# A change to a kernel

A Trainium2 kernel in raw Bass. Each change is traced through the code before it is run; then its result is given, and at the end why.

## The inputs

From the reference program:

~~~python
kernel_name = 'mk_cond_seq_d4_seqx_r4_dba1d1'
~~~

The reference program's inputs, by name, type and shape:

~~~text
x: float32 [16, 256, 256]
cond_1024: float32 [16, 256]
L0_cond_ln_g: float32 [256]
L0_cond_ln_b: float32 [256]
L0_cond_W1: float32 [256, 256]
L0_cond_b1: float32 [256]
L0_cond_W2: float32 [256, 8192]
L0_cond_b2: float32 [8192]
L1_cond_adaln_mamba_w: float32 [256, 768]
L1_cond_adaln_mamba_b: float32 [768]
L1_cond_adaln_mlp_w: float32 [256, 768]
L1_cond_adaln_mlp_b: float32 [768]
L1_cond_mlp_w1: float32 [256, 512]
L1_cond_mlp_w2: float32 [256, 512]
L1_cond_mlp_w3: float32 [512, 256]
L1_cond_fwd_in_w: float32 [256, 1024]
L1_cond_fwd_xproj_w: float32 [512, 640]
L1_cond_fwd_dt_bias: float32 [512]
L1_cond_fwd_A_log: float32 [512, 64]
L1_cond_fwd_D: float32 [512]
L1_cond_fwd_out_w: float32 [512, 256]
L1_cond_bwd_in_w: float32 [256, 1024]
L1_cond_bwd_xproj_w: float32 [512, 640]
L1_cond_bwd_dt_bias: float32 [512]
L1_cond_bwd_A_log: float32 [512, 64]
L1_cond_bwd_D: float32 [512]
L1_cond_bwd_out_w: float32 [512, 256]
L2_cond_W_mod: float32 [256, 1536]
L2_cond_b_mod: float32 [1536]
L2_cond_W_qkv: float32 [256, 3072]
L2_cond_W_out: float32 [1024, 256]
L2_cond_b_out: float32 [256]
L2_cond_W1: float32 [256, 1024]
L2_cond_b1: float32 [1024]
L2_cond_W2: float32 [1024, 256]
L2_cond_b2: float32 [256]
L3_cond_Wqkv: float32 [256, 768]
L3_cond_bqkv: float32 [768]
L3_cond_Wproj: float32 [256, 256]
L3_cond_bproj: float32 [256]
L3_cond_W1: float32 [256, 1024]
L3_cond_b1: float32 [1024]
L3_cond_W2: float32 [1024, 256]
L3_cond_b2: float32 [256]
L3_cond_Wt: float32 [256, 1536]
L3_cond_bt: float32 [1536]
L3_cond_g1: float32 [256]
L3_cond_be1: float32 [256]
L3_cond_g2: float32 [256]
L3_cond_be2: float32 [256]
~~~

## The kernel

This version passes the check below. Parts that the changes do not touch are left out, as marked.

~~~python
import numpy as np
from contextlib import ExitStack
import concourse.bass as bass
from concourse import mybir
F32 = mybir.dt.float32
BF16 = mybir.dt.bfloat16
ALU = mybir.AluOpType
ACT = mybir.ActivationFunctionType
AX = mybir.AxisListType
P = 128
NB, T, D = 16, 256, 256
PAIR = 2
UNITS = NB // PAIR
N = PAIR * T
FC = D // P
# ... lines 16 to 26 left out
H = 16
DH2, DH3 = 64, 16
PADH = 32
MLP = 1024
VEC = {}
def _columns():
    at = 0
# ... lines 34 to 38 left out
        VEC[name] = (at, at + n)
        at += n
    return at
NVEC = _columns()
MOD = {n: 2 * k for k, n in enumerate(
    ("m_sh", "m_sc", "m_g", "p_sh", "p_sc", "p_g",
     "a2_sh", "a2_sc", "a2_g", "f2_sh", "f2_sc", "f2_g",
     "a3_sh", "a3_sc", "a3_g", "f3_sh", "f3_sc", "f3_g"))}
NMOD = 36
def wait(eng, sem, value):
    if isinstance(value, int) and value <= 0:
        return
    eng.wait_ge(sem, value)
def release(nc, sems):
    nc.clear_and_free_semaphores(sems)
    nc.all_engine_barrier()
def over_units(eng, body, count=UNITS):
    body(0)
    with eng.Fori(1, count) as i:
        body(i)
def conditioning(nc, ctx, io, keep, scratch):
    sems = []
    with ExitStack() as c:
        def sb(name, shape, dt=F32):
            return c.enter_context(nc.sbuf_tensor(name, shape, dt))
        def sem(name):
            sems.append(nc.alloc_semaphore(name="c_" + name))
            return sems[-1]
        vec, mod, wa = keep["vec"], keep["mod"], keep["wa"]
        cond = sb("cond", [P, FC, NB])
        ones = sb("c_ones", [P, P])
        w1 = sb("w1", [P, FC, D])
# ... lines 71 to 74 left out
        xc = sb("c_xc", [P, FC, NB])
        sq = sb("c_sq", [P, FC, NB])
        rstd = sb("c_rstd", [P, NB])
        xn = sb("c_xn", [P, FC, NB])
        hn = sb("c_hn", [P, FC, NB])
        hid = sb("c_hid", [P, FC, NB])
# ... lines 81 to 87 left out
        ps = c.enter_context(nc.psum_tensor("c_ps", [P, 4, 512], F32))
# ... lines 89 to 91 left out
            sem(n) for n in ("ones", "mean", "xc", "sq", "var", "rstd", "xn", "hn"))
        ln_done, hid_mm, hid_done, sil_done, wa_mm, bb_mm, bb_done, mod_mm, mod_done = (
            sem(n) for n in ("ln", "hidmm", "hid", "sil", "wamm", "bbmm", "bb", "modmm", "mod"))
# ... lines 95 to 247 left out
    sems = []
    with ExitStack() as c:
        def sb(name, shape, dt=F32):
            return c.enter_context(nc.sbuf_tensor("p_" + name, shape, dt))
        def sem(name):
            sems.append(nc.alloc_semaphore(name="p_" + name))
            return sems[-1]
        vec, mod, wa = keep["vec"], keep["mod"], keep["wa"]
        ones = sb("ones", [P, P])
        ident = sb("ident", [P, P])
# ... lines 258 to 265 left out
        xc = sb("xc", [P, FC, N])
        sq = sb("sq", [P, FC, N])
        rstd = sb("rstd", [P, N])
# ... lines 269 to 343 left out
            def _(pool):
                pool.memset(ident[:], 0.0).then_inc(s["z1"], 1)
                pool.wait_ge(s["z1"], 1)
                pool.affine_select(out=ident[:], in_=ident[:], compare_op=ALU.not_equal, fill=1.0, base=0,
                                   pattern=[[-1, P]], channel_multiplier=1).then_inc(s["const"], 1)
                def unit(i):
                    for r in range(2):
                        k = 2 * i + r
                        wait(pool, s["dt_done"], k + 1)
                        wait(pool, s["xs_done"], k + 1)
                        wait(pool, s["ut_mm"], k)
                        pool.tensor_tensor(u[:], dt_[:], xs[:], ALU.mult).then_inc(s["u_done"], 1)
                over_units(pool, unit)
# ... lines 357 to 529 left out
                    dve.tensor_copy(keep["mb"][:], mod[:, :, bass.ds(PAIR * i, PAIR)].rearrange("p m b -> p b m")
                                    ).then_inc(s["vec_b"], 1)
# ... lines 532 to 622 left out
def scan(nc, ctx, io, keep, scratch):
# ... lines 624 to 628 left out
    RING = 6
    HB = 3
# ... lines 631 to 635 left out
    sems = []
    with ExitStack() as c:
        def sb(name, shape, dt=F32):
            return c.enter_context(nc.sbuf_tensor("s_" + name, shape, dt))
        def sem(name):
            sems.append(nc.alloc_semaphore(name="s_" + name))
            return sems[-1]
# ... lines 643 to 652 left out
        ident = sb("ident", [P, P])
# ... lines 654 to 657 left out
        py = [c.enter_context(nc.psum_tensor(f"s_py{e}", [P, 512], F32)) for e in range(2)]
# ... lines 659 to 923 left out
class Jobs:
    def __init__(self, jobs, ring, base=0, start=None):
        self.start = start or {"mm": 0, "v": 0, "a": 0}
        self.names = [n for n, _, _ in jobs]
        self.reader = [e for _, e, _ in jobs]
        self.ring, self.base, self.count = ring, base, len(jobs)
        assert self.count % ring == 0
        self.per = {e: sum(n for _, r, n in jobs if r == e) for e in "va"}
        self.upto = [sum(n for _, r, n in jobs[:k + 1] if r == e) for k, (_, e, _) in enumerate(jobs)]
    def bank(self, name):
        return self.base + self.names.index(name) % self.ring
    def made(self, i, name):
        return self.start["mm"] + i * self.count + self.names.index(name) + 1
    def taken(self, i, name):
        k = self.names.index(name)
        return self.start[self.reader[k]] + i * self.per[self.reader[k]] + self.upto[k]
    def before(self, i, name):
        k = self.names.index(name) - self.ring
        at = i if k >= 0 else i - 1
        return self.reader[k], self.start[self.reader[k]] + at * self.per[self.reader[k]] + self.upto[k]
def finish_scan(nc, ctx, io, keep, scratch):
    sems = []
    with ExitStack() as c:
        def sb(name, shape, dt=F32):
            return c.enter_context(nc.sbuf_tensor("f_" + name, shape, dt))
        def sem(name):
            sems.append(nc.alloc_semaphore(name="f_" + name))
            return sems[-1]
        mod, mb = keep["mod"], keep["mb"]
        HC = 2 * D // P
        ow = sb("ow", [P, 2, IC, D])
        w1, w2 = sb("w1", [P, FC, 2 * D]), sb("w2", [P, FC, 2 * D])
        w3 = sb("w3", [P, HC, D])
        ones = sb("ones", [P, P])
# ... lines 958 to 962 left out
        x2, xc, sq, h, xo = (sb(n, [P, FC, N]) for n in ("x2", "xc", "sq", "h", "xo"))
        rstd = sb("rstd", [P, N])
        gate, prod = sb("gate", [P, HC, N]), sb("prod", [P, HC, N])
        ps = c.enter_context(nc.psum_tensor("f_ps", [P, 8, 512], F32))
        jobs = Jobs([("po0", "v", 2), ("po1", "v", 2), ("mean", "v", 1), ("var", "a", 1)]
                    + [(f"{w}{m}", e, 1) for m in range(HC) for w, e in (("g", "a"), ("l", "v"))]
                    + [("out0", "v", 2), ("out1", "v", 2)], 7)
# ... lines 970 to 974 left out
        with nc.Block() as block:
            @block.sync
            def _(sp):
# ... lines 978 to 981 left out
                def unit(i):
# ... lines 983 to 1001 left out
            def _(pe):
                pe.wait_ge(s["w_in"], 80)
                pe.wait_ge(s["ones"], 1)
                def unit(i):
# ... lines 1006 to 1040 left out
            def _(act):
                def unit(i):
                    wait(act, s["xn_done"], i)
                    wait(act, s["taken_v"], jobs.taken(i, "mean"))
                    act.activation(sq[:], xc[:], ACT.Square).then_inc(s["sq_done"], 1)
                    wait(act, s["mm"], jobs.made(i, "var"))
                    act.activation(rstd[:], ps[:, jobs.bank("var"), :], ACT.Ln, bias=keep["eps"][:]
                                   ).then_inc(s["taken_a"], 1)
                    wait(act, s["taken_a"], jobs.taken(i, "var"))
                    act.activation(rstd[:], rstd[:], ACT.Exp, scale=-0.5).then_inc(s["rstd_done"], 1)
                    for m in range(HC):
                        wait(act, s["mm"], jobs.made(i, f"g{m}"))
                        act.activation(gate[:, m, :], ps[:, jobs.bank(f"g{m}"), :], ACT.Silu).then_inc(s["taken_a"], 1)
                over_units(act, unit)
            @block.vector
            def _(dve):
                dve.memset(ones[:], 1.0 / D).then_inc(s["ones"], 1)
                def unit(i):
# ... lines 1059 to 1072 left out
                    for m in range(FC):
                        wait(dve, s["mm"], jobs.made(i, f"po{m}"))
                        for b in range(PAIR):
                            cols = slice(b * T, (b + 1) * T)
                            ch = MOD["m_g"] + m
# ... lines 1078 to 1082 left out
                    dve.tensor_tensor(xc[:], x2[:], ps[:, jobs.bank("mean"), None, :].to_broadcast([P, FC, N]),
                                      ALU.subtract).then_inc(s["taken_v"], 1)
# ... lines 1085 to 1088 left out
                    for m in range(FC):
                        for b in range(PAIR):
                            cols = slice(b * T, (b + 1) * T)
                            sc, sh = MOD["p_sc"] + m, MOD["p_sh"] + m
# ... lines 1093 to 1100 left out
                    for m in range(FC):
                        wait(dve, s["mm"], jobs.made(i, f"out{m}"))
                        for b in range(PAIR):
                            cols = slice(b * T, (b + 1) * T)
                            ch = MOD["p_g"] + m
# ... lines 1106 to 1110 left out
def transformer(nc, ctx, io, keep, scratch, layer, x_from, x_to):
    HR, dh = (DH2, DH2) if layer == 2 else (PADH, DH3)
    HT = P // HR
    MT = H // HT
    VW = H * HR
    VB = VW // 512
    HEADS = PAIR * H
    TILES = PAIR * MT
    MC = MLP // P
    SCALE = dh ** -0.5
    RING = 4
    NORM, TURN, PV = 2, 3, 4
    sems = []
    with ExitStack() as c:
        def sb(name, shape, dt=F32):
            return c.enter_context(nc.sbuf_tensor(f"t{layer}_" + name, shape, dt))
        def sem(name):
            sems.append(nc.alloc_semaphore(name=f"t{layer}_" + name))
            return sems[-1]
        vec, mod, mb = keep["vec"], keep["mod"], keep["mb"]
        wqkv = sb("wqkv", [P, FC, 3 * VW])
        wo = sb("wo", [P, MT, D])
        w1 = sb("w1", [P, FC, MLP])
        w2 = sb("w2", [P, MC, D])
        ones, ident = sb("ones", [P, P]), sb("ident", [P, P])
        x, x2, xc, h, xo = (sb(n, [P, FC, N]) for n in ("x", "x2", "xc", "h", "xo"))
        sq = h
        tmp = sb("tmp", [P, N])
        rstd = sb("rstd", [P, N])
        kf = sb("k", [P, MT, N])
        qf = sb("q", [P, MT, N]) if layer == 2 else sb("q", [P, MT, HT, N])
        vt = sb("v", [P, N // P, VW])
        o = sb("o", [P, MT, N])
        hid = qf if MT == MC else sb("hid", [P, MC, N])
        prob = [sb(f"prob{e}", [P, 2, T]) for e in range(RING)]
        probt = [sb(f"probt{e}", [P, 2, T]) for e in range(2)]
        nmax = [sb(f"nmax{e}", [P, 2]) for e in range(RING)]
        rsum = [sb(f"rsum{e}", [P, 2]) for e in range(RING)]
        rinv = [sb(f"rinv{e}", [P, 2]) for e in range(RING)]
        ps = c.enter_context(nc.psum_tensor(f"t{layer}_ps", [P, 8, 512], F32))
        jobs = Jobs([(f"{w}{m}", "v", 1) for w in "qk" for m in range(MT)]
                    + [(f"v{t}_{m}", "a", 1) for t in range(N // P) for m in range(VB)]
                    + [("proj0", "v", 2), ("proj1", "v", 2), ("mean2", "v", 1), ("var2", "a", 1)]
                    + [(f"f{m}", "a", 1) for m in range(MC)]
                    + [("mean1", "v", 1), ("out0", "v", 2), ("var1", "a", 1), ("out1", "v", 2)], 2, base=6,
                    start={"mm": 2, "v": 1, "a": 1})
        s = {n: sem(n) for n in ("w_in ones ident zero x_in vec_b vec_n mm taken_v taken_a sq ln rstd xn h s_mm max exp recip "
                                 "norm t_mm pt pv o_done x2_done xo_done x_out").split()}
        mbn = sb("mbn", [P, PAIR, NMOD])
        steps = {1: ("mean1", "var1", f"a{layer}"), 2: ("mean2", "var2", f"f{layer}")}
        bo, b1, b2 = (VEC[f"{n}{layer}"][0] for n in ("bo", "b1", "b2"))
        BEFORE = -1
        before = {"mean1": (7, 1), "var1": (6, 2)}
        def bank(name, i=0):
            return ps[:, before[name][0] if i is BEFORE else jobs.bank(name), :]
        def made(i, name):
            return before[name][1] if i is BEFORE else jobs.made(i, name)
        def taken(i, name):
            return 1 if i is BEFORE else jobs.taken(i, name)
        with nc.Block() as block:
            @block.sync
            def _(sp):
                for dst, name in ((wqkv, f"Wqkv{layer}"), (wo, f"Wo{layer}"), (w1, f"W1{layer}"), (w2, f"W2{layer}")):
                    sp.dma_start(dst[:], io[name].rearrange("(c p) m -> p c m", p=P)).then_inc(s["w_in"], 16)
                sp.dma_start(x[:], x_from[0]).then_inc(s["x_in"], 16)
                def unit(i):
                    wait(sp, s["x2_done"], 2 * i + 2)
                    sp.dma_start(x[:], x_from[(i + 1) % UNITS]).then_inc(s["x_in"], 16)
                    wait(sp, s["xo_done"], 2 * i + 2)
                    sp.dma_start(x_to[i], xo[:]).then_inc(s["x_out"], 16)
                over_units(sp, unit)
                sp.wait_ge(s["x_in"], 16 * (UNITS + 1))
                sp.wait_ge(s["x_out"], 16 * UNITS)
            @block.gpsimd
            def _(pool):
                pool.memset(ident[:], 0.0).then_inc(s["ident"], 1)
                pool.wait_ge(s["ident"], 1)
                pool.affine_select(out=ident[:], in_=ident[:], compare_op=ALU.not_equal, fill=1.0, base=0,
                                   pattern=[[-1, P]], channel_multiplier=1).then_inc(s["ident"], 1)
            @block.tensor
            def _(pe):
                def linear(i, name, pairs):
                    e, value = jobs.before(i, name)
                    wait(pe, s["taken_" + e], value)
                    for k, (w, v) in enumerate(pairs):
                        mm = pe.matmul(bank(name), w, v, start=(k == 0), stop=(k == len(pairs) - 1))
                    mm.then_inc(s["mm"], 1)
                def scores(i, n):
                    wait(pe, s["exp"], i * HEADS + n - 1)
                    b, tile, lo = n // H, (n % H) // HT, HR * (n % HT)
                    for e in range(2):
                        cols = slice(b * T + e * P, b * T + (e + 1) * P)
                        if layer == 2:
                            q, k = qf[lo:lo + HR, tile, cols], kf[lo:lo + HR, tile, b * T:(b + 1) * T]
                        else:
                            q, k = qf[:, tile, n % HT, cols], kf[:, tile, b * T:(b + 1) * T]
                        mm = pe.matmul(ps[:, n % 2, e * T:(e + 1) * T], q, k, start=True, stop=True)
                    mm.then_inc(s["s_mm"], 1)
# ... lines 1209 to 1216 left out
                def values(i, n):
                    wait(pe, s["pt"], i * HEADS + n + 1)
                    b, tile, lo = n // H, n // HT, HR * (n % HT)
                    if n % HT == 0:
                        wait(pe, s["o_done"], i * TILES + tile - 1)
                    for kb in range(2):
                        mm = pe.matmul(ps[lo:lo + HR, 4 + tile % 2, 0:T],
                                       vt[:, 2 * b + kb, (n % H) * HR:(n % H + 1) * HR],
                                       probt[n % 2][:, kb, :], start=(kb == 0), stop=(kb == 1))
                    mm.then_inc(s["pv"], 1)
                pe.wait_ge(s["w_in"], 64)
                pe.wait_ge(s["ones"], 1)
                pe.wait_ge(s["ident"], 2)
                pe.wait_ge(s["x_in"], 16)
                for name, v in (("mean1", x), ("var1", sq)):
                    if name == "var1":
                        pe.wait_ge(s["sq"], 1)
# ... lines 1234 to 1236 left out
                def unit(i):
# ... lines 1238 to 1247 left out
                    wait(pe, s["taken_v"], jobs.taken(i, f"k{MT - 1}"))
                    wait(pe, s["taken_a"], jobs.taken(i, f"v{N // P - 1}_{VB - 1}"))
# ... lines 1250 to 1256 left out
                    wait(pe, s["o_done"], TILES * (i + 1))
                    for m in range(FC):
                        linear(i, f"proj{m}", [(wo[:, k, m * P:(m + 1) * P], o[:, k, :]) for k in range(MT)])
                    wait(pe, s["x2_done"], 2 * i + 2)
                    linear(i, "mean2", [(ones[:], x2[:, k, :]) for k in range(FC)])
                    wait(pe, s["sq"], 2 * i + 2)
# ... lines 1263 to 1266 left out
                    wait(pe, s["taken_a"], jobs.taken(i, f"f{MC - 1}"))
                    wait(pe, s["x_in"], 16 * (i + 2))
                    linear(i, "mean1", [(ones[:], x[:, k, :]) for k in range(FC)])
                    linear(i, "out0", [(w2[:, k, 0:P], hid[:, k, :]) for k in range(MC)])
                    wait(pe, s["sq"], 2 * i + 3)
# ... lines 1272 to 1275 left out
            def _(act):
                def norm(i, g):
                    mean, var, _ = steps[g]
                    wait(act, s["taken_v"], taken(i, mean))
                    wait(act, s["mm"], made(i, mean))
                    act.activation(sq[:], xc[:], ACT.Square).then_inc(s["sq"], 1)
                    wait(act, s["mm"], made(i, var))
                    act.activation(rstd[:], bank(var, i), ACT.Ln, bias=keep["eps"][:]).then_inc(s["taken_a"], 1)
                    wait(act, s["taken_a"], taken(i, var))
                    act.activation(rstd[:], rstd[:], ACT.Exp, scale=-0.5).then_inc(s["rstd"], 1)
                norm(BEFORE, 1)
                def unit(i):
                    for t in range(N // P):
                        for m in range(VB):
                            wait(act, s["mm"], jobs.made(i, f"v{t}_{m}"))
                            act.copy(vt[:, t, m * 512:(m + 1) * 512], bank(f"v{t}_{m}")).then_inc(s["taken_a"], 1)
                    for n in range(HEADS + TURN):
                        if n < HEADS:
                            at = n % RING
                            wait(act, s["max"], i * HEADS + n + 1)
                            wait(act, s["t_mm"], i * HEADS + n + 1 - RING)
                            for e in range(2):
                                op = act.activation(prob[at][:, e, :], ps[:, n % 2, e * T:(e + 1) * T], ACT.Exp,
                                                    bias=nmax[at][:, e:e + 1], accum_out=rsum[at][:, e:e + 1])
                            op.then_inc(s["exp"], 1)
                        if n >= TURN:
                            m = n - TURN
                            wait(act, s["t_mm"], i * HEADS + m + 1)
                            wait(act, s["pv"], i * HEADS + m - 1)
# ... lines 1305 to 1307 left out
                    for m in range(MC):
                        wait(act, s["mm"], jobs.made(i, f"f{m}"))
                        act.activation(hid[:, m, :], bank(f"f{m}"), ACT.Gelu, bias=vec[:, b1 + m:b1 + m + 1]
                                       ).then_inc(s["taken_a"], 1)
# ... lines 1312 to 1314 left out
            def _(dve):
                def centre(i, g, source):
                    mean = steps[g][0]
                    wait(dve, s["mm"], made(i, mean))
                    dve.tensor_tensor(xc[:], source[:], bank(mean, i)[:, None, :].to_broadcast([P, FC, N]),
                                      ALU.subtract).then_inc(s["taken_v"], 1)
                def scale(i, g, n, vectors):
                    mean, _, name = steps[g]
                    wait(dve, s["rstd"], n)
                    wait(dve, s["taken_v"], taken(i, mean))
                    dve.tensor_tensor(xc[:], xc[:], rstd[:, None, :].to_broadcast([P, FC, N]), ALU.mult
                                      ).then_inc(s["xn"], 1)
                    wait(dve, s["xn"], n)
                    for m in range(FC):
                        for b in range(PAIR):
                            cols = slice(b * T, (b + 1) * T)
                            sc, sh = MOD[name + "_sc"] + m, MOD[name + "_sh"] + m
                            dve.tensor_scalar(h[:, m, cols], xc[:, m, cols], vectors[:, b, sc:sc + 1],
                                              vectors[:, b, sh:sh + 1], ALU.mult, ALU.add).then_inc(s["h"], 1)
                def residual(i, g, what, m, bias, dst, source, done):
                    wait(dve, s["mm"], jobs.made(i, f"{what}{m}"))
                    wait(dve, s[done], 2 * i + m)
                    for b in range(PAIR):
                        cols = slice(b * T, (b + 1) * T)
                        ch = MOD[steps[g][2] + "_g"] + m
                        dve.tensor_scalar(tmp[:, cols], ps[:, jobs.bank(f"{what}{m}"), cols],
                                          vec[:, bias + m:bias + m + 1], mb[:, b, ch:ch + 1],
                                          ALU.add, ALU.mult).then_inc(s["taken_v"], 1)
                    wait(dve, s["taken_v"], jobs.taken(i, f"{what}{m}"))
                    dve.tensor_tensor(dst[:, m, :], tmp[:], source[:, m, :], ALU.add).then_inc(s[done], 1)
                if layer == 3:
                    dve.memset(qf[:], 0.0).then_inc(s["zero"], 1)
                    dve.wait_ge(s["zero"], 1)
                dve.memset(ones[:], 1.0 / D).then_inc(s["ones"], 1)
                dve.tensor_copy(mbn[:], mod[:, :, 0:PAIR].rearrange("p m b -> p b m")).then_inc(s["vec_n"], 1)
                dve.wait_ge(s["x_in"], 16)
                centre(BEFORE, 1, x)
                dve.wait_ge(s["vec_n"], 1)
                scale(BEFORE, 1, 1, mbn)
                def unit(i):
                    wait(dve, s["xo_done"], 2 * i)
                    dve.tensor_copy(mb[:], mod[:, :, bass.ds(PAIR * i, PAIR)].rearrange("p m b -> p b m")
                                    ).then_inc(s["vec_b"], 1)
                    wait(dve, s["h"], 8 * i + 4)
                    dve.tensor_copy(mbn[:], mod[:, :, bass.ds(PAIR * ((i + 1) % UNITS), PAIR)].rearrange("p m b -> p b m")
                                    ).then_inc(s["vec_n"], 1)
                    wait(dve, s["vec_b"], i + 1)
                    for w, dst in (("q", qf), ("k", kf)):
                        for m in range(MT):
                            name = f"{w}{m}"
                            wait(dve, s["mm"], jobs.made(i, name))
                            factor = SCALE if w == "q" else 1.0
                            at = VEC[f"b{w}3"][0] + m
                            if layer == 3 and w == "q":
                                for g in range(HT):
                                    lo, hi = HR * g, HR * (g + 1)
                                    op = dve.tensor_scalar(dst[lo:hi, m, g, :], ps[lo:hi, jobs.bank(name), :],
                                                           vec[lo:hi, at:at + 1], factor, ALU.add, ALU.mult)
                            elif layer == 3:
                                op = dve.tensor_scalar(dst[:, m, :], bank(name), vec[:, at:at + 1], factor,
                                                       ALU.add, ALU.mult)
                            else:
                                op = dve.tensor_scalar(dst[:, m, :], bank(name), factor, None, ALU.mult)
                            op.then_inc(s["taken_v"], 1)
                    for n in range(HEADS + PV + 1):
                        if NORM <= n < HEADS + NORM:
                            m = n - NORM
                            wait(dve, s["exp"], i * HEADS + m + 1)
                            at = m % RING
                            dve.reciprocal(rinv[at][:], rsum[at][:]).then_inc(s["recip"], 1)
                            wait(dve, s["recip"], i * HEADS + m + 1)
                            for e in range(2):
                                op = dve.tensor_scalar(prob[at][:, e, :], prob[at][:, e, :],
                                                       rinv[at][:, e:e + 1], None, ALU.mult)
                            op.then_inc(s["norm"], 1)
                        if n < HEADS:
                            wait(dve, s["s_mm"], i * HEADS + n + 1)
                            wait(dve, s["exp"], i * HEADS + n + 1 - RING)
                            dve.tensor_reduce(nmax[n % RING][:], ps[:, n % 2, :].rearrange("p (a t) -> p a t", t=T),
                                              axis=AX.X, op=ALU.max, negate=True).then_inc(s["max"], 1)
                        m = n - PV - 1
                        if 0 <= m < HEADS and m % HT == HT - 1:
                            tile = m // HT
                            wait(dve, s["pv"], i * HEADS + m + 1)
                            wait(dve, s["mm"], jobs.made(i, "proj1") - jobs.count)
                            b, col = tile // MT, tile % MT
                            out, src = o[:, col, b * T:(b + 1) * T], ps[:, 4 + tile % 2, 0:T]
                            if layer == 3:
                                at = VEC["bv3"][0] + col
                                op = dve.tensor_scalar(out, src, vec[:, at:at + 1], None, ALU.add)
                            else:
                                op = dve.tensor_copy(out, src)
                            op.then_inc(s["o_done"], 1)
                    for m in range(FC):
                        residual(i, 1, "proj", m, bo, x2, x, "x2_done")
                    wait(dve, s["x2_done"], 2 * i + 2)
                    centre(i, 2, x2)
                    scale(i, 2, 2 * i + 2, mb)
                    wait(dve, s["x_in"], 16 * (i + 2))
                    wait(dve, s["h"], 8 * i + 8)
                    centre(i, 1, x)
                    wait(dve, s["x_out"], 16 * i)
                    residual(i, 2, "out", 0, b2, xo, x2, "xo_done")
                    wait(dve, s["vec_n"], i + 2)
                    scale(i, 1, 2 * i + 3, mbn)
# ... lines 1420 to 1429 stand in the diff
    d3 = dram("D3", [2, IC, UNITS, PARTS, PAIR, T // TS, P, TS], BF16)
    u3 = dram("U3", [2, IC, UNITS, PARTS, PAIR, TC, P, P], BF16)
    b3 = dram("B3", [2, UNITS, PARTS, PARTS, PAIR, TC, P, PAIR * S], BF16)
    c2 = dram("C2", [2, UNITS, P, T, PAIR])
    y = dram("Y", [2, IC, UNITS, P, PAIR, T])
    scratch = {
        "A3": dram("A3", [2 * IC, PARTS, PARTS, PAIR, P, PAIR * S], BF16),
        "BB": dram("BB", [2, RANK, NB, D]),
        "X1": dram("X1", [UNITS, P, FC, N]), "X2": dram("X2", [UNITS, P, FC, N]),
        "X4": dram("X4", [UNITS, P, FC, N]),
        "SZ": dram("SZ", [2, UNITS, P, IC, N]), "SK": dram("SK", [2, UNITS, P, IC, N]),
        "D3": d3, "U3": u3, "B3": b3, "C2": c2, "Y": y,
        "D3f": d3.rearrange("r m i j b c d t -> (r m i) j b c d t"),
        "U3f": u3.rearrange("r m i j b c t d -> (r m i) j b c t d"),
        "B3f": b3.rearrange("r n i j b c t f -> (r n) i j b c t f"),
        "C2f": c2.rearrange("r i p t b -> (r i) p t b"),
        "Yf": y.rearrange("r m i p b t -> (r m i) p b t"),
    }
    with ExitStack() as ctx:
        def sb(name, shape, dt=F32):
            return ctx.enter_context(nc.sbuf_tensor(name, shape, dt))
        keep = {"vec": sb("vec", [P, NVEC]), "mod": sb("mod", [P, NMOD, NB]), "wa": sb("wa", [P, 32, NB]),
                "eps": sb("eps", [P, 1]), "mb": sb("mb", [P, PAIR, NMOD]),
                "wab": sb("wab", [P, PAIR, 2, RANK, FC])}
        conditioning(nc, ctx, io, keep, scratch)
        prepare(nc, ctx, io, keep, scratch)
        scan(nc, ctx, io, keep, scratch)
        finish(nc, ctx, io, keep, scratch, out)
def columns(v):
    return v.reshape(-1, P).T
def padded(v):
    v = v.reshape(v.shape[:-1] + (H, DH3))
    out = np.zeros(v.shape[:-1] + (PADH,), v.dtype)
    out[..., :DH3] = v
    return out.reshape(v.shape[:-2] + (H * PADH,))
def layout(a):
    def b2(q):
        w = q.reshape(q.shape[:-1] + (4, D, RANK))
        w = np.swapaxes(w, -1, -2)
        return (np.ascontiguousarray(w[..., 0::2, :, :]).reshape(q.shape[:-1] + (4096,)),
                np.ascontiguousarray(w[..., 1::2, :, :]).reshape(q.shape[:-1] + (4096,)))
    w2a, w2b = b2(a["L0_cond_W2"])
    b2a, b2b = b2(a["L0_cond_b2"])
    bq, bk, bv = (padded(v) for v in np.split(a["L3_cond_bqkv"], 3))
    wq, wk, wv = (padded(v) for v in np.split(a["L3_cond_Wqkv"], 3, axis=1))
    vecs = {"ln_g": a["L0_cond_ln_g"], "ln_b": a["L0_cond_ln_b"], "l0b1": a["L0_cond_b1"], "l0b2a": b2a,
            "mod_b": np.concatenate([a["L1_cond_adaln_mamba_b"], a["L1_cond_adaln_mlp_b"],
                                     a["L2_cond_b_mod"], a["L3_cond_bt"]]),
            "g1": a["L3_cond_g1"], "be1": a["L3_cond_be1"], "g2": a["L3_cond_g2"], "be2": a["L3_cond_be2"],
            "dtb0": a["L1_cond_fwd_dt_bias"], "dtb1": a["L1_cond_bwd_dt_bias"],
            "D0": a["L1_cond_fwd_D"], "D1": a["L1_cond_bwd_D"],
            "bo2": a["L2_cond_b_out"], "b12": a["L2_cond_b1"], "b22": a["L2_cond_b2"],
            "bq3": bq, "bk3": bk, "bv3": bv, "bo3": a["L3_cond_bproj"], "b13": a["L3_cond_b1"],
            "b23": a["L3_cond_b2"]}
    return {
        "vecs": np.concatenate([columns(vecs[n]) for n in VEC], axis=1),
# ... lines 1486 to 1499 left out
def kernel(**inputs):
# ... lines 1501 to 1505 left out
    io = {n[3:]: nc.dram_tensor(n, v.shape, mybir.dt.from_np(v.dtype), kind="ExternalInput").ap()
# ... lines 1507 to 1512 left out
~~~

## The check

Each version is built for the chip and then run in the instruction-level simulator with its race detector on. The run must end, and the outputs must be finite and agree with the reference within bounds. A version can fail by a data race, a semaphore race, a deadlock, NaN or inf, wrong values, a read of memory that it has not written, or a refusal by the build. The simulator fills memory that was never written with NaN and refuses most reads of bytes that still belong to an earlier tile.

## Change 1, to the kernel above

~~~diff
--- before.py
+++ after.py
@@ -1420,10 +1420,346 @@
                     residual(i, 2, "out", 1, b2, xo, x2, "xo_done")
                 over_units(dve, unit)
     release(nc, sems)
+def transformer3(nc, ctx, io, keep, scratch, x_from, x_to):
+    layer = 3
+    HR, dh = PADH, DH3
+    HT = P // HR
+    MT = H // HT
+    VW = H * HR
+    HEADS = PAIR * H
+    QUADS = HEADS // HT
+    MC = MLP // P
+    SCALE = dh ** -0.5
+    SR, TR, PR = 2, 3, 4
+    LT, LP = 6, 8
+    AUG = DH3
+    sems = []
+    with ExitStack() as c:
+        def sb(name, shape, dt=F32):
+            return c.enter_context(nc.sbuf_tensor(f"t{layer}_" + name, shape, dt))
+        def sem(name):
+            sems.append(nc.alloc_semaphore(name=f"t{layer}_" + name))
+            return sems[-1]
+        vec, mod, mb = keep["vec"], keep["mod"], keep["mb"]
+        wqkv = sb("wqkv", [P, FC, 3 * VW])
+        wo = sb("wo", [P, MT, D])
+        w1 = sb("w1", [P, FC, MLP])
+        w2 = sb("w2", [P, MC, D])
+        ones, ident = sb("ones", [P, P]), sb("ident", [P, P])
+        x, x2, xc, h, xo = (sb(n, [P, FC, N]) for n in ("x", "x2", "xc", "h", "xo"))
+        sq = h
+        tmp = sb("tmp", [P, N])
+        rstd = sb("rstd", [P, N])
+        kf = sb("k", [P, MT, N])
+        qf = sb("q", [P, MT, N])
+        vt = sb("v", [P, N // P, H, HR])
+        o = sb("o", [P, MT, N])
+        osum = [sb(f"osum{e}", [P, N]) for e in range(2)]
+        hid = sb("hid", [P, MC, N])
+        prob = [sb(f"prob{e}", [P, 2, T]) for e in range(PR)]
+        nmax = [sb(f"nmax{e}", [P, 2, P]) for e in range(2)]
+        rsum = sb("rsum", [P, N])
+        sel = sb("sel", [P, P])
+        mask, kbias, bias_o = sb("mask", [P, 1]), sb("kbias", [P, MT]), sb("bias_o", [P, FC])
+        ps = c.enter_context(nc.psum_tensor(f"t{layer}_ps", [P, 8, 512], F32))
+        jobs = Jobs([(f"{w}{m}", "v", 1) for w in "qk" for m in range(MT)]
+                    + [(f"v{t}", "a", 1) for t in range(N // P)]
+                    + [("proj0", "v", 2), ("proj1", "v", 2), ("mean2", "v", 1), ("var2", "a", 1)]
+                    + [(f"f{m}", "a", 1) for m in range(MC)]
+                    + [("mean1", "v", 1), ("out0", "v", 2), ("var1", "a", 1), ("out1", "v", 2)], 2, base=6,
+                    start={"mm": 2, "v": 1, "a": 1})
+        s = {n: sem(n) for n in ("w_in ones ident zero sel mask kbias bo_mm bias_o x_in vec_b vec_n mm taken_v taken_a sq ln "
+                                 "rstd xn h s_mm max turn_mm aug st_mm exp pv o_copy sel_mm recip o_done x2_done xo_done x_out").split()}
+        mbn = sb("mbn", [P, PAIR, NMOD])
+        steps = {1: ("mean1", "var1", f"a{layer}"), 2: ("mean2", "var2", f"f{layer}")}
+        bo, b1, b2 = (VEC[f"{n}{layer}"][0] for n in ("bo", "b1", "b2"))
+        BEFORE = -1
+        before = {"mean1": (7, 1), "var1": (6, 2)}
+        def bank(name, i=0):
+            return ps[:, before[name][0] if i is BEFORE else jobs.bank(name), :]
+        def made(i, name):
+            return before[name][1] if i is BEFORE else jobs.made(i, name)
+        def taken(i, name):
+            return 1 if i is BEFORE else jobs.taken(i, name)
+        with nc.Block() as block:
+            @block.sync
+            def _(sp):
+                for dst, name in ((wqkv, f"Wqkv{layer}"), (wo, f"Wo{layer}"), (w1, f"W1{layer}"), (w2, f"W2{layer}")):
+                    sp.dma_start(dst[:], io[name].rearrange("(c p) m -> p c m", p=P)).then_inc(s["w_in"], 16)
+                sp.dma_start(x[:], x_from[0]).then_inc(s["x_in"], 16)
+                def unit(i):
+                    wait(sp, s["x2_done"], 2 * i + 2)
+                    sp.dma_start(x[:], x_from[(i + 1) % UNITS]).then_inc(s["x_in"], 16)
+                    wait(sp, s["xo_done"], 2 * i + 2)
+                    sp.dma_start(x_to[i], xo[:]).then_inc(s["x_out"], 16)
+                over_units(sp, unit)
+                sp.wait_ge(s["x_in"], 16 * (UNITS + 1))
+                sp.wait_ge(s["x_out"], 16 * UNITS)
+            @block.gpsimd
+            def _(pool):
+                pool.memset(ident[:], 0.0).then_inc(s["ident"], 1)
+                pool.wait_ge(s["ident"], 1)
+                pool.affine_select(out=ident[:], in_=ident[:], compare_op=ALU.not_equal, fill=1.0, base=0,
+                                   pattern=[[-1, P]], channel_multiplier=1).then_inc(s["ident"], 1)
+            @block.tensor
+            def _(pe):
+                def linear(i, name, pairs):
+                    e, value = jobs.before(i, name)
+                    wait(pe, s["taken_" + e], value)
+                    for k, (w, v) in enumerate(pairs):
+                        mm = pe.matmul(bank(name), w, v, start=(k == 0), stop=(k == len(pairs) - 1))
+                    mm.then_inc(s["mm"], 1)
+                def where(n):
+                    return n // (2 * HT), n // HT % 2, slice(HR * (n % HT), HR * (n % HT + 1))
+                def scores(i, n):
+                    tile, b, rows = where(n)
+                    wait(pe, s["max"], i * HEADS + n + 1 - SR)
+                    for e in range(2):
+                        mm = pe.matmul(ps[:, n % SR, e * T:(e + 1) * T], qf[rows, tile, b * T + e * P:b * T + (e + 1) * P],
+                                       kf[rows, tile, b * T:(b + 1) * T], start=True, stop=True)
+                    mm.then_inc(s["s_mm"], 1)
+                def turn_max(i, t):
+                    wait(pe, s["max"], i * HEADS + HT * (t + 1))
+                    wait(pe, s["aug"], i * QUADS + t)
+                    for e in range(2):
+                        mm = pe.transpose(ps[:, SR + TR, e * P:(e + 1) * P], nmax[t % 2][:, e, :], ident[:])
+                    mm.then_inc(s["turn_mm"], 1)
+                def scores_t(i, n):
+                    tile, b, rows = where(n)
+                    wait(pe, s["aug"], i * QUADS + n // HT + 1)
+                    wait(pe, s["exp"], i * HEADS + n + 1 - TR)
+                    for kb in range(2):
+                        mm = pe.matmul(ps[:, SR + n % TR, kb * T:(kb + 1) * T],
+                                       kf[rows, tile, b * T + kb * P:b * T + (kb + 1) * P],
+                                       qf[rows, tile, b * T:(b + 1) * T], start=True, stop=True)
+                    mm.then_inc(s["st_mm"], 1)
+                def values(i, n):
+                    tile, b, rows = where(n)
+                    wait(pe, s["exp"], i * HEADS + n + 1)
+                    if n % (2 * HT) == 0:
+                        wait(pe, s["o_done"], i * MT + tile - 1)
+                    for kb in range(2):
+                        mm = pe.matmul(ps[rows, 6 + tile % 2, b * T:(b + 1) * T], vt[:, 2 * b + kb, HT * tile + n % HT, :],
+                                       prob[n % PR][:, kb, :], start=(kb == 0), stop=(kb == 1))
+                    mm.then_inc(s["pv"], 1)
+                def spread_sums(i, tile):
+                    wait(pe, s["o_copy"], i * MT + tile + 1)
+                    pe.matmul(ps[:, 6 + tile % 2, :], sel[:], osum[tile % 2][:], start=True, stop=True).then_inc(s["sel_mm"], 1)
+                pe.wait_ge(s["w_in"], 64)
+                pe.wait_ge(s["ones"], 1)
+                pe.wait_ge(s["ident"], 2)
+                for m in range(FC):
+                    for k in range(MT):
+                        mm = pe.matmul(ps[:, 0, m:m + 1], wo[:, k, m * P:(m + 1) * P],
+                                       vec[:, VEC["bv3"][0] + k:VEC["bv3"][0] + k + 1], start=(k == 0), stop=(k == MT - 1))
+                mm.then_inc(s["bo_mm"], 1)
+                pe.wait_ge(s["bias_o"], 1)
+                pe.wait_ge(s["sel"], 1)
+                pe.wait_ge(s["zero"], 5)
+                pe.wait_ge(s["x_in"], 16)
+                for name, v in (("mean1", x), ("var1", sq)):
+                    if name == "var1":
+                        pe.wait_ge(s["sq"], 1)
+                    for k in range(FC):
+                        mm = pe.matmul(bank(name, BEFORE), ones[:], v[:, k, :], start=(k == 0), stop=(k == FC - 1))
+                    mm.then_inc(s["mm"], 1)
+                def unit(i):
+                    wait(pe, s["h"], 8 * i + 4)
+                    for w in range(2):
+                        for m in range(MT):
+                            linear(i, f"{'qk'[w]}{m}", [(wqkv[:, k, w * VW + m * P:w * VW + (m + 1) * P], h[:, k, :])
+                                                        for k in range(FC)])
+                    for t in range(N // P):
+                        e, value = jobs.before(i, f"v{t}")
+                        wait(pe, s["taken_" + e], value)
+                        for k in range(FC):
+                            mm = pe.matmul(bank(f"v{t}")[:, 0:H * DH3], h[:, k, t * P:(t + 1) * P],
+                                           wqkv[:, k, 2 * VW:3 * VW].rearrange("p (h w) -> p h w", w=HR)[:, :, 0:DH3],
+                                           start=(k == 0), stop=(k == FC - 1))
+                        mm.then_inc(s["mm"], 1)
+                    wait(pe, s["taken_v"], jobs.taken(i, f"k{MT - 1}"))
+                    wait(pe, s["taken_a"], jobs.taken(i, f"v{N // P - 1}"))
+                    for n in range(HEADS + LP + 3):
+                        if n < HEADS:
+                            scores(i, n)
+                        if n % HT == 0 and 0 < n <= HEADS:
+                            turn_max(i, n // HT - 1)
+                        if 0 <= n - LT < HEADS:
+                            scores_t(i, n - LT)
+                        if 0 <= n - LP < HEADS:
+                            values(i, n - LP)
+                        m = n - LP - 2
+                        if 0 <= m < HEADS and m % (2 * HT) == 2 * HT - 1:
+                            spread_sums(i, m // (2 * HT))
+                    wait(pe, s["o_done"], MT * (i + 1))
+                    for m in range(FC):
+                        linear(i, f"proj{m}", [(wo[:, k, m * P:(m + 1) * P], o[:, k, :]) for k in range(MT)])
+                    wait(pe, s["x2_done"], 2 * i + 2)
+                    linear(i, "mean2", [(ones[:], x2[:, k, :]) for k in range(FC)])
+                    wait(pe, s["sq"], 2 * i + 2)
+                    linear(i, "var2", [(ones[:], sq[:, k, :]) for k in range(FC)])
+                    wait(pe, s["h"], 8 * i + 8)
+                    for m in range(MC):
+                        linear(i, f"f{m}", [(w1[:, k, m * P:(m + 1) * P], h[:, k, :]) for k in range(FC)])
+                    wait(pe, s["taken_a"], jobs.taken(i, f"f{MC - 1}"))
+                    wait(pe, s["x_in"], 16 * (i + 2))
+                    linear(i, "mean1", [(ones[:], x[:, k, :]) for k in range(FC)])
+                    linear(i, "out0", [(w2[:, k, 0:P], hid[:, k, :]) for k in range(MC)])
+                    wait(pe, s["sq"], 2 * i + 3)
+                    linear(i, "var1", [(ones[:], sq[:, k, :]) for k in range(FC)])
+                    linear(i, "out1", [(w2[:, k, P:2 * P], hid[:, k, :]) for k in range(MC)])
+                over_units(pe, unit)
+            @block.scalar
+            def _(act):
+                def norm(i, g):
+                    mean, var, _ = steps[g]
+                    wait(act, s["taken_v"], taken(i, mean))
+                    wait(act, s["mm"], made(i, mean))
+                    act.activation(sq[:], xc[:], ACT.Square).then_inc(s["sq"], 1)
+                    wait(act, s["mm"], made(i, var))
+                    act.activation(rstd[:], bank(var, i), ACT.Ln, bias=keep["eps"][:]).then_inc(s["taken_a"], 1)
+                    wait(act, s["taken_a"], taken(i, var))
+                    act.activation(rstd[:], rstd[:], ACT.Exp, scale=-0.5).then_inc(s["rstd"], 1)
+                norm(BEFORE, 1)
+                def unit(i):
+                    for t in range(N // P):
+                        wait(act, s["mm"], jobs.made(i, f"v{t}"))
+                        act.copy(vt[:, t, :, 0:DH3], bank(f"v{t}")[:, 0:H * DH3].rearrange("p (h w) -> p h w", w=DH3)
+                                 ).then_inc(s["taken_a"], 1)
+                    for n in range(LT, HEADS + LP + 2):
+                        m = n - LT
+                        if m < HEADS:
+                            wait(act, s["st_mm"], i * HEADS + m + 1)
+                            wait(act, s["pv"], i * HEADS + m + 1 - PR)
+                            act.activation(prob[m % PR][:].rearrange("p a t -> p (a t)"), ps[:, SR + m % TR, :], ACT.Exp
+                                           ).then_inc(s["exp"], 1)
+                        m = n - LP - 1
+                        if 0 <= m < HEADS and m % (2 * HT) == 2 * HT - 1:
+                            tile = m // (2 * HT)
+                            wait(act, s["pv"], i * HEADS + m + 1)
+                            wait(act, s["o_done"], i * MT + tile - 1)
+                            act.copy(osum[tile % 2][:], ps[:, 6 + tile % 2, :]).then_inc(s["o_copy"], 1)
+                    norm(i, 2)
+                    for m in range(MC):
+                        wait(act, s["mm"], jobs.made(i, f"f{m}"))
+                        act.activation(hid[:, m, :], bank(f"f{m}"), ACT.Gelu, bias=vec[:, b1 + m:b1 + m + 1]
+                                       ).then_inc(s["taken_a"], 1)
+                    norm(i, 1)
+                over_units(act, unit)
+            @block.vector
+            def _(dve):
+                def centre(i, g, source):
+                    mean = steps[g][0]
+                    wait(dve, s["mm"], made(i, mean))
+                    dve.tensor_tensor(xc[:], source[:], bank(mean, i)[:, None, :].to_broadcast([P, FC, N]),
+                                      ALU.subtract).then_inc(s["taken_v"], 1)
+                def scale(i, g, n, vectors):
+                    mean, _, name = steps[g]
+                    wait(dve, s["rstd"], n)
+                    wait(dve, s["taken_v"], taken(i, mean))
+                    dve.tensor_tensor(xc[:], xc[:], rstd[:, None, :].to_broadcast([P, FC, N]), ALU.mult
+                                      ).then_inc(s["xn"], 1)
+                    wait(dve, s["xn"], n)
+                    for m in range(FC):
+                        for b in range(PAIR):
+                            cols = slice(b * T, (b + 1) * T)
+                            sc, sh = MOD[name + "_sc"] + m, MOD[name + "_sh"] + m
+                            dve.tensor_scalar(h[:, m, cols], xc[:, m, cols], vectors[:, b, sc:sc + 1],
+                                              vectors[:, b, sh:sh + 1], ALU.mult, ALU.add).then_inc(s["h"], 1)
+                def residual(i, g, what, bias, m, dst, source, done):
+                    wait(dve, s["mm"], jobs.made(i, f"{what}{m}"))
+                    wait(dve, s[done], 2 * i + m)
+                    for b in range(PAIR):
+                        cols = slice(b * T, (b + 1) * T)
+                        ch = MOD[steps[g][2] + "_g"] + m
+                        dve.tensor_scalar(tmp[:, cols], ps[:, jobs.bank(f"{what}{m}"), cols],
+                                          bias, mb[:, b, ch:ch + 1],
+                                          ALU.add, ALU.mult).then_inc(s["taken_v"], 1)
+                    wait(dve, s["taken_v"], jobs.taken(i, f"{what}{m}"))
+                    dve.tensor_tensor(dst[:, m, :], tmp[:], source[:, m, :], ALU.add).then_inc(s[done], 1)
+                dve.memset(vt[:], 0.0).then_inc(s["zero"], 1)
+                for e in range(2):
+                    dve.memset(nmax[e][:], 0.0).then_inc(s["zero"], 1)
+                dve.wait_ge(s["zero"], 3)
+                dve.memset(vt[:, 0:2, :, AUG], 1.0).then_inc(s["zero"], 1)
+                dve.memset(vt[:, 2:4, :, AUG], 1.0).then_inc(s["zero"], 1)
+                dve.wait_ge(s["ident"], 2)
+                heads = ident[:].rearrange("p (g w) -> p g w", w=HR)[:, :, AUG]
+                dve.tensor_copy(sel[:].rearrange("p (g w) -> p g w", w=HR), heads[:, :, None].to_broadcast([P, HT, HR])
+                                ).then_inc(s["sel"], 1)
+                dve.tensor_reduce(mask[:], heads, axis=AX.X, op=ALU.add).then_inc(s["mask"], 1)
+                dve.wait_ge(s["mask"], 1)
+                dve.tensor_tensor(kbias[:], vec[:, VEC["bk3"][0]:VEC["bk3"][0] + MT], mask[:].to_broadcast([P, MT]), ALU.add
+                                  ).then_inc(s["kbias"], 1)
+                dve.wait_ge(s["bo_mm"], 1)
+                dve.tensor_tensor(bias_o[:], ps[:, 0, 0:FC], vec[:, bo:bo + FC], ALU.add).then_inc(s["bias_o"], 1)
+                dve.wait_ge(s["kbias"], 1)
+                dve.wait_ge(s["bias_o"], 1)
+                dve.memset(ones[:], 1.0 / D).then_inc(s["ones"], 1)
+                dve.tensor_copy(mbn[:], mod[:, :, 0:PAIR].rearrange("p m b -> p b m")).then_inc(s["vec_n"], 1)
+                dve.wait_ge(s["x_in"], 16)
+                centre(BEFORE, 1, x)
+                dve.wait_ge(s["vec_n"], 1)
+                scale(BEFORE, 1, 1, mbn)
+                def unit(i):
+                    wait(dve, s["xo_done"], 2 * i)
+                    dve.tensor_copy(mb[:], mod[:, :, bass.ds(PAIR * i, PAIR)].rearrange("p m b -> p b m")
+                                    ).then_inc(s["vec_b"], 1)
+                    wait(dve, s["h"], 8 * i + 4)
+                    dve.tensor_copy(mbn[:], mod[:, :, bass.ds(PAIR * ((i + 1) % UNITS), PAIR)].rearrange("p m b -> p b m")
+                                    ).then_inc(s["vec_n"], 1)
+                    wait(dve, s["vec_b"], i + 1)
+                    for w, dst in (("q", qf), ("k", kf)):
+                        for m in range(MT):
+                            name = f"{w}{m}"
+                            wait(dve, s["mm"], jobs.made(i, name))
+                            at = VEC["bq3"][0] + m
+                            if w == "q":
+                                op = dve.tensor_scalar(dst[:, m, :], bank(name), vec[:, at:at + 1], SCALE, ALU.add, ALU.mult)
+                            else:
+                                op = dve.tensor_scalar(dst[:, m, :], bank(name), kbias[:, m:m + 1], None, ALU.add)
+                            op.then_inc(s["taken_v"], 1)
+                    for n in range(HEADS + LP + 4):
+                        if n < HEADS:
+                            t = n // HT
+                            wait(dve, s["s_mm"], i * HEADS + n + 1)
+                            wait(dve, s["turn_mm"], i * QUADS + t - 1)
+                            out = nmax[t % 2][:].rearrange("p e (g w) -> p g e w", w=HR)[:, n % HT, :, AUG]
+                            dve.tensor_reduce(out, ps[:, n % SR, :].rearrange("p (a t) -> p a t", t=T),
+                                              axis=AX.X, op=ALU.max, negate=True).then_inc(s["max"], 1)
+                        if n % HT == 0 and 0 < n <= HEADS:
+                            t = n // HT - 1
+                            wait(dve, s["turn_mm"], i * QUADS + t + 1)
+                            part = qf[:, t // 2, t % 2 * T:(t % 2 + 1) * T]
+                            dve.tensor_tensor(part, part, ps[:, SR + TR, 0:T], ALU.add).then_inc(s["aug"], 1)
+                        m = n - LP - 3
+                        if 0 <= m < HEADS and m % (2 * HT) == 2 * HT - 1:
+                            tile = m // (2 * HT)
+                            wait(dve, s["sel_mm"], i * MT + tile + 1)
+                            wait(dve, s["mm"], jobs.made(i, "proj1") - jobs.count)
+                            dve.reciprocal(rsum[:], ps[:, 6 + tile % 2, :]).then_inc(s["recip"], 1)
+                            wait(dve, s["recip"], i * MT + tile + 1)
+                            dve.tensor_tensor(o[:, tile, :], osum[tile % 2][:], rsum[:], ALU.mult
+                                              ).then_inc(s["o_done"], 1)
+                    for m in range(FC):
+                        residual(i, 1, "proj", bias_o[:, m:m + 1], m, x2, x, "x2_done")
+                    wait(dve, s["x2_done"], 2 * i + 2)
+                    centre(i, 2, x2)
+                    scale(i, 2, 2 * i + 2, mb)
+                    wait(dve, s["x_in"], 16 * (i + 2))
+                    wait(dve, s["h"], 8 * i + 8)
+                    centre(i, 1, x)
+                    wait(dve, s["x_out"], 16 * i)
+                    residual(i, 2, "out", vec[:, b2:b2 + 1], 0, xo, x2, "xo_done")
+                    wait(dve, s["vec_n"], i + 2)
+                    scale(i, 1, 2 * i + 3, mbn)
+                    residual(i, 2, "out", vec[:, b2 + 1:b2 + 2], 1, xo, x2, "xo_done")
+                over_units(dve, unit)
+    release(nc, sems)
 def finish(nc, ctx, io, keep, scratch, out):
     finish_scan(nc, ctx, io, keep, scratch)
     transformer(nc, ctx, io, keep, scratch, 2, scratch["X2"], scratch["X4"])
-    transformer(nc, ctx, io, keep, scratch, 3, scratch["X4"], out)
+    transformer3(nc, ctx, io, keep, scratch, scratch["X4"], out)
 def program(nc, io, out):
     def dram(name, shape, dt=F32):
         return nc.dram_tensor(name, shape, dt, kind="Internal").ap()
~~~

### Trace

1. The diff, hunk by hunk.
 - New `transformer3` tiles: `vt` [P,4,16,32], `qf` [P,4,512], `osum` x2, `prob` x4, `nmax` x2 as [P,2,P], `rsum` [P,N], `sel`, `mask`, `kbias`, `bias_o`. PSUM is `ps` with 8 banks.
 - New semaphores: `sel mask kbias bo_mm bias_o turn_mm aug st_mm o_copy sel_mm`; `ln`, `ones`, `ident`, `zero` and others stay.
 - Sync and gpsimd blocks: weights, `x`, stores; `ident`.
 - Tensor block: a bias product into bank 0 (`bo_mm`), then the mean1/var1 prologue. Per unit: scores in banks 0-1, transposed scores in 2-4, the turned maximum in bank 5, values and spread sums in 6-7.
 - Scalar block: `vt` copies into columns 0:16, Exp over a whole bank, `osum` copies.
 - Vector block: setup of `vt`, `nmax`, `sel`, `mask`, `kbias`, `bias_o`, `ones`, `mbn`, then the units.
 - `finish` calls `transformer3` in place of `transformer(..., 3, ...)`.

2. Sizes. With P=128 and PADH=32: HT=4, MT=4, VW=512, HEADS=32, QUADS=8, MC=8. Per partition: `wqkv` 12288, `wo` 4096, `w1` and `w2` 8192 each, the five x-like tiles 20480, `hid` 16384, `k`, `q`, `v`, `o` 8192 each, `prob` 8192, and roughly 14 KiB for the rest. That is about 125 KiB. `q` shrank from 32 KiB to 8 KiB, so space is no concern beside the retained tiles. The PSUM tensor takes exactly the 8 banks, each product at most 512 fp32 wide.

3. Sync and gpsimd start-up. `w_in` gets 4 x 16 = 64, matching `pe.wait_ge(s["w_in"], 64)`. `ident` gets 1 from the memset and 1 from the select, matching the waits for 2. `x_in` reaches 16 from the first load with no wait in front. These three arrive without help from any compute engine.

4. Vector start-up, in order. `dve.memset(vt[:], 0.0)` and two `nmax` memsets bring `zero` to 3; the wait for 3 passes; two more memsets into column AUG=16 bring it to 5. Does the later wait for 5 on the tensor queue hold? Yes, these increments need nothing. The wait on `ident` passes. `sel` is built from `ident` columns 16, 48, 80, 112, so sel[p,m]=1 only where p = 32*(m//32)+16. `mask` is 1 on those four rows. After `dve.wait_ge(s["mask"], 1)`, `kbias` is `bk3` plus the mask. All their inputs are written: `vec` by earlier phases, `ident` under its wait.

5. The next vector lines are `dve.wait_ge(s["bo_mm"], 1)`, the `bias_o` addition, waits on `kbias` and `bias_o`, and only then `dve.memset(ones[:], 1.0 / D).then_inc(s["ones"], 1)`. So `ones` stays at 0 until `bo_mm` reaches 1. Who raises `bo_mm`?

6. Tensor start-up, in order: `pe.wait_ge(s["w_in"], 64)`, `pe.wait_ge(s["ones"], 1)`, `pe.wait_ge(s["ident"], 2)`, then the loops of products into `ps[:, 0, m:m + 1]`, ending in `mm.then_inc(s["bo_mm"], 1)`. The wait on `ones` stands in front of the only increment of `bo_mm`. At this point `w_in` = 64, `ident` = 2, `ones` = 0, `bo_mm` = 0. The tensor queue is held for `ones`; the vector queue is held for `bo_mm`.

7. Could another increment open the cycle? `s` is allocated inside `transformer3`, and `ones` is incremented only by that vector memset. The gpsimd block touches `ident` alone; the scalar block starts with `norm(BEFORE, 1)`, whose first wait is on `taken_v` for 1, which the vector engine first raises in `centre(BEFORE, 1, x)`, behind the held wait. Sync passes its loads and stops on `x2_done`. Could the pulling ahead of weight loads help? It does not produce a product's completion increment, and a queue's later matmuls do not pass the wait; the Trainium skill's TensorE page lets only LDWEIGHTS move ahead, with matmuls in program order. The cycle stands on every schedule.

8. Could an operand be refused at build before this? The bias product has fp32 operands, `wo` columns of 128 as stationary and one moving column, out [128,1]. Transposes are fp32 into fp32 PSUM. Score slices begin at partitions 0, 32, 64, 96, the tile positions the TensorE page asks for, and value outputs begin there too. Vector additions take at most one PSUM tensor each (`bank`, `ps[:, 0, 0:FC]`, `ps[:, SR + TR, 0:T]`). The gpsimd block touches no PSUM. Broadcast views such as `heads[:, :, None].to_broadcast([P, HT, HR])` keep the partition dimension first. No refusal is visible.

9. Could a race be met earlier within this function? Before the stall, the vector engine's writes go to separate tiles or sit behind waits; `sel` and `mask` only read `ident`. The two AUG memsets follow the wait for `zero` at 3. The scalar engine has issued nothing.

10. Remaining places, briefly. The values bank for tile 2 waits for `o_done` at 4i+1, so tile 0 is finished; `proj` waits for `MT * (i + 1)`. Row AUG of each `vt` head gives the sum, `sel` spreads it, and `rsum` divides. For n=0 in unit 0, `turn_mm` is compared with -1 and skipped; for t=2 it needs 1, which the turn of t=0 gives. Prob slot m%4 waits for `pv` at m-3, matching four slots. The `wo` rows that meet the AUG row of `o` depend on `layout` lines left out, which is open, though execution never reaches it.

11. Weighing. The earlier phases are untouched, so the run gets to the start of `transformer3`. There the `ones`/`bo_mm` cycle is certain on every schedule and precedes any use of the new arithmetic. Nothing visible makes the build refuse an operand first. The forecast is that the tensor and vector engines wait on each other for ever.

Verdict before the run: it deadlocks (chance of passing: 2 in 100).

### Result

The version deadlocked.

~~~text
DeadlockException: Deadlock detected!
simulate(): machine quiescent with 6 timeline(s) still parked — deadlock:
  Core 0: DVE waits for PE, PE waits for DVE.
  The program has branches, so an instruction said to be still to come may never run.
  Core 0: DVE is stuck at I-19580 (TensorTensor, kernel.py:1695): t3_bo_mm (Sem107) is 0 and must be >= 1. PE I-18001 (Matmult, kernel.py:1553) would add 1, but comes 8 instructions after I-17993, where PE is stuck.
  Core 0: PE is stuck at I-17993 (EventSemaphore, just before kernel.py:1553): t3_ones (Sem101) is 0 and must be >= 1. DVE I-19583 (Memset, kernel.py:1698) would add 1, but comes 2 instructions after I-19580, where DVE is stuck.
  Core 0: PL is stuck at I-20176 (EventSemaphore, just before kernel.py:53): barrier_Pool_Activation_PE_DVE_SP_gather (Sem96) is 0 and must be >= 4. SP I-20173 (Drain) would add 1, but comes 13 instructions after I-17950, where SP is stuck; 7 more instructions would add to it.
  Core 0: SP is stuck at I-17950 (DMACopy, kernel.py:1492): t3_x2_done (Sem131) is 0 and must be >= 2. DVE I-19741 (TensorTensor, kernel.py:1679) would add 1, but comes 97 instructions after I-19580, where DVE is stuck; 3 more instructions would add to it.
  Core 0: ACT is stuck at I-19141 (EventSemaphore, just before kernel.py:1618): t3_taken_v (Sem113) is 0 and must be >= 1. DVE I-19587 (TensorTensor, kernel.py:1654) would add 1, but comes 5 instructions after I-19580, where DVE is stuck; 36 more instructions would add to it.
~~~

## Trying a fix

Step 6, with step 5, found it: DVE is stuck at `t3_bo_mm` 0 of 1, PE at `t3_ones` 0 of 1. The ACT, SP and PL lines follow from that. The bias product never reads `ones`, so its wait can move behind the product, before `mean1`.

~~~diff
--- before.py
+++ after.py
@@ -1547,5 +1547,4 @@
                     pe.matmul(ps[:, 6 + tile % 2, :], sel[:], osum[tile % 2][:], start=True, stop=True).then_inc(s["sel_mm"], 1)
                 pe.wait_ge(s["w_in"], 64)
-                pe.wait_ge(s["ones"], 1)
                 pe.wait_ge(s["ident"], 2)
                 for m in range(FC):
@@ -1555,4 +1554,5 @@
                 mm.then_inc(s["bo_mm"], 1)
                 pe.wait_ge(s["bias_o"], 1)
+                pe.wait_ge(s["ones"], 1)
                 pe.wait_ge(s["sel"], 1)
                 pe.wait_ge(s["zero"], 5)
~~~

PE can now raise `bo_mm` from `wo` and `vec` alone; DVE then raises `bias_o` and `ones`, and `mean1` still waits for `ones`. No count or space changes. The risk is the attention code, which has not run yet: its slot waits and engine order recount cleanly, while the padding of row `AUG` in `wo` rests on left-out `layout` lines. It is likely zero, so a pass is expected. Chance of passing: 88 in 100.

The patched version failed with a data race.

~~~text
RaceCondition: Single-core race (core 0)
WRITE(t3_rsum) without proper synchronization with prior op READ(t3_rsum) which is DVE instruction #4232, but this WRITE is only synchronized with DVE instructions through #4231.
Prior Instruction I-19732 : DVE TensorTensor wait:S[t3_recip]>=3 out=[dt.float32@t3_o_set+1024:[[2048, 128], [1, 512]]] in=[dt.float32@t3_osum0_set:[[512, 128], [1, 512]], dt.float32@t3_rsum_set:[[512, 128], [1, 512]]] op=AluOpType.mult  update:S[t3_o_done]++1
Current Instruction I-19734 : DVE Reciprocal wait:S[t3_sel_mm]>=4 out=[dt.float32@t3_rsum_set:[[512, 128], [1, 512]]] in=[dt.float32@t3_ps_set+3584:[[4096, 128], [1, 512]]]  update:S[t3_recip]++1
~~~

### A second try, on top of the first

The first fault is gone: the units now run, and a race that the deadlock hid shows. The prior op is the `o` product of tile 2, reading `rsum` (`recip` >= 3, offset 1024, `osum0`). The current op is the reciprocal of tile 3, overwriting `rsum` after only `sel_mm` >= 4. For tiles 0 to 2 later maxima and score waits lead back past the product. Tile 2 is divided at n = 34 and tile 3 at n = 42, both after the last maximum at n = 31, and `sel_mm` 4 rests on nothing the tile 2 product signals. The change introduced the single `rsum`, without a wait for its previous reader. A repair can wait for the previous `o_done`: 4i + tile. A second buffer would cost space needlessly. `tmp`, `xc`, `nmax` and `osum` already have such waits.

~~~diff
--- before.py
+++ after.py
@@ -1737,4 +1737,5 @@
                             tile = m // (2 * HT)
                             wait(dve, s["sel_mm"], i * MT + tile + 1)
+                            wait(dve, s["o_done"], i * MT + tile)
                             wait(dve, s["mm"], jobs.made(i, "proj1") - jobs.count)
                             dve.reciprocal(rsum[:], ps[:, 6 + tile % 2, :]).then_inc(s["recip"], 1)
~~~

Before tile 3 the wait asks for `o_done` 3, which the reported product raises; at tile 0 it asks for 4i, already raised by the previous unit and skipped in unit 0. The increment stands earlier in the same queue, so no cycle can form. Space is unchanged. What remains is an unseen race at a unit's end or in the second unit, and the `wo` padding in left-out lines; other reuses recount as guarded, so a pass is likely. Chance of passing: 88 in 100.

The patched version passed the check.

The runs confirm both parts: after the first patch the units ran, and with the wait on `o_done` the whole check passed (not run on a chip). Both faults are cured. For tiles 0 to 2 the new wait adds no order that was missing; no part of the change is given up. "its slot waits and engine order recount cleanly" was false: `rsum` had no wait for its previous reader. The forecasts guessed at padding in left-out `layout` lines.

## Why change 1 failed

The rule for the deadlock comes from the code and the message: a wait is never released when every increment that could release it stands, directly or through other queues, behind that same wait. In `transformer` PE's wait on `ones` was harmless, because the memset of `ones` stood before every DVE wait on PE and no `bo_mm` existed.

The rule for the race comes from its message: a compute instruction's rewrite of a tile needs an awaited increment, or an explicit drain, ordered after its last reader, even when both run on DVE. In `transformer` the reciprocal wrote one of four `rinv` tiles, and its wait on `exp` led back past the reader: that exponential had waited for `t_mm` of the slot's previous head. That `t_mm` in turn follows `norm` is likely, but the lines of PE that would show it are left out.

A chip would be harmed by the cycle too. The Trainium skill's hang page gives an unsatisfiable set of semaphore waits as a cause of a kernel hang, and its TensorE page lets only LDWEIGHTS be pulled ahead. The failing version was not run on a chip.

The trace in hindsight. The forecast was right. Steps 5 to 7 decided it: the `ones` memset behind the `bo_mm` wait, the `bo_mm` increment behind the `ones` wait, and no other source for either.

Step 3 is false where it says that the three semaphores arrive without help from any compute engine: both increments of `ident` come from GpSimd. They need no increment from the tensor or vector engine, so the deadlock argument stands.

Step 2 is false in its total, "about 125 KiB": the listed tiles take 110592 bytes and the rest 14140, so 124732 bytes, or 121.8 KiB.

The result settles step 8's doubt, since the program was built and simulated. Step 10's doubt about the `wo` rows rested on left-out lines; the patched version's agreement with the reference settles it for the check. Step 10 also passed over the reuse of the single `rsum` tile, which the run after the first patch showed to be a race.

To carry over. When a change adds a start-up exchange between two engines, list each queue's waits and increments in program order and confirm that no engine's only increment stands behind a wait that the other engine can answer only after receiving it. When a ring of tiles becomes one tile, find the wait that orders each rewrite after the last reader, also at the end of the loop, where other traffic no longer supplies it.
